# A change to a kernel

A Trainium2 kernel in Tile. Each change is traced through the code before it is run; then its result is given, and at the end why.

## The inputs

From the reference program:

~~~python
kernel_name = 'mk_adaln_d2_jaxref_r8_4d150e'
~~~

The reference program's inputs, by name, type and shape:

~~~text
L0_attn_x: float32 [4, 1024, 128]
L0_attn_qkv_w: float32 [384, 128]
L0_attn_out_w: float32 [128, 128]
L0_attn_out_b: float32 [128]
L0_ffn_router_w: float32 [8, 128]
L0_ffn_expert_w1: float32 [8, 512, 128]
L0_ffn_expert_b1: float32 [8, 512]
L0_ffn_expert_w2: float32 [8, 128, 512]
L0_ffn_expert_b2: float32 [8, 128]
L0_c: float32 [4, 128]
L0_wmod: float32 [128, 768]
L1_attn_in_proj_w: float32 [384, 128]
L1_attn_in_proj_b: float32 [384]
L1_attn_out_proj_w: float32 [128, 128]
L1_attn_out_proj_b: float32 [128]
L1_attn_Qp_w: float32 [64, 128]
L1_attn_Qp_b: float32 [64]
L1_attn_Kp_w: float32 [64, 128]
L1_attn_Kp_b: float32 [64]
L1_attn_Vp_w: float32 [128, 128]
L1_attn_Vp_b: float32 [128]
L1_attn_lam: float32 []
L1_attn_ff1_w: float32 [512, 128]
L1_attn_ff1_b: float32 [512]
L1_attn_ff2_w: float32 [128, 512]
L1_attn_ff2_b: float32 [128]
L1_attn_ln1_g: float32 [128]
L1_attn_ln1_b: float32 [128]
L1_attn_ln2_g: float32 [128]
L1_attn_ln2_b: float32 [128]
L1_ffn_Wr: float32 [128, 8]
L1_ffn_W1: float32 [8, 128, 512]
L1_ffn_b1: float32 [8, 512]
L1_ffn_W2: float32 [8, 512, 128]
L1_ffn_b2: float32 [8, 128]
L1_c: float32 [4, 128]
L1_wmod: float32 [128, 768]
~~~

## The kernel

This version passes the check below. Parts that the changes do not touch are left out, as marked.

~~~python
import math
from contextlib import ExitStack
import concourse.bass as bass
import concourse.tile as tile
from concourse import mybir
from concourse.masks import make_causal_mask, make_identity, make_upper_triangular
from concourse._compat import with_exitstack
F32 = mybir.dt.float32
AF = mybir.ActivationFunctionType
ALU = mybir.AluOpType
AX = mybir.AxisListType
PSUM = bass.MemoryType.PSUM
P = 128
B, T, C = 4, 1024, 128
NT = T // P
NH = T // 512
E, FF, NK = 8, 512, 4
H, DH, R = 16, 8, 64
G = 4
KK = int(T * 0.2)
CAP = int(T / E * 1.25)
PLACES = (384, CAP)
PARTS = (3, 2)
FAR = 65536.0
EPS = 1e-5
MASKED = -3.0e38
KEY_MIN, KEY_PAD, KEY_CHOSEN = -88.0, -1000.0, -2000.0
SEEK, AIM, DEV = 5, KK - 8, 0.8532
MID = float(T - (AIM + KK))
WIDE, STAY = 0.5, 0.85
ROWS = ["out_b", "vp_b", "ff2_b", "ln1_g", "ln1_b", "ln2_g", "ln2_b"]
@with_exitstack
def kernel_body(ctx: ExitStack, tc: tile.TileContext, a: dict, out: bass.AP):
    nc = tc.nc
    const = ctx.enter_context(tc.tile_pool(name="const", bufs=1))
    small = ctx.enter_context(tc.tile_pool(name="small", bufs=2))
    early_ctx = ExitStack()
    early = early_ctx.enter_context(tc.tile_pool(name="early", bufs=1))
    def load(name, shape, src, eng, pool=const):
        t = pool.tile(shape, F32, name=name)
        eng.dma_start(out=t, in_=src)
        return t
    x = const.tile([P, B, NT, C], F32, name="x")
# ... lines 44 to 68 left out
    o_w = const.tile([P, C], F32, name="o_w")
# ... lines 70 to 85 left out
    ident = const.tile([P, P], F32, name="ident")
    make_identity(nc, ident)
    causal = early.tile([P, P], F32, name="causal")
    make_causal_mask(nc, causal, mask_val=MASKED)
    earlier = const.tile([P, P], F32, name="earlier")
    make_upper_triangular(nc, earlier, diag=False)
    ones = const.tile([P, P], F32, name="ones")
    nc.gpsimd.memset(ones, 1.0)
    mhalf = const.tile([P, NT], F32, name="mhalf")
    nc.gpsimd.memset(mhalf, -0.5)
    halves = const.tile([P, NT], F32, name="halves")
    nc.gpsimd.memset(halves, 0.5)
    place = const.tile([P, 4, 8], F32, name="place")
# ... lines 99 to 101 left out
    for l in range(2):
        base.append(const.tile([P, E], F32, name=f"base{l}"))
        for e in range(E):
            nc.vector.memset(base[l][:, e : e + 1], float(e * PLACES[l] + 1))
    zero = early.tile([P, 256], F32, name="zero")
# ... lines 107 to 109 left out
    flags = const.tile([P, 2, B, NT], F32, name="flags")
    nc.vector.memset(flags, 0.0)
    ninth = const.tile([P, 1], F32, name="ninth")
# ... lines 113 to 116 left out
    sig = const.tile([P, 1], F32, name="sig")
# ... lines 118 to 120 left out
    osig = const.tile([P, 1], F32, name="osig")
# ... lines 122 to 124 left out
    with tc.tile_pool(name="mod", bufs=2) as mp, tc.tile_pool(
        name="mod_ps", bufs=2, space=PSUM
    ) as mps:
        for l in range(2):
            wm = mp.tile([P, 6 * C], F32, name="wm")
            nc.sync.dma_start(out=wm, in_=a[f"wmod{l}"])
            sg = mp.tile([P, B], F32, name="sg")
            nc.scalar.activation(sg, cT[l], AF.Sigmoid)
            sc = mp.tile([P, B], F32, name="sc")
            nc.vector.tensor_mul(sc, sg, cT[l])
            pc = mps.tile([P, 6, B], F32, name="pc")
# ... lines 136 to 139 left out
            cl = const.tile([P, 6, B], F32, name=f"cols{l}")
            nc.vector.tensor_copy(cl, pc)
            for k in (1, 4):
                nc.vector.tensor_scalar_add(cl[:, k, :], cl[:, k, :], 1.0)
            cols.append(cl)
            br = (const if l else early).tile([P, B, 4 if l else 2, C], F32, name=f"brow{l}")
            for b in range(B):
                scb = mp.tile([P, P], F32, name="scb")
                nc.vector.tensor_copy(scb, sc[:, b : b + 1].to_broadcast([P, P]))
                pr = mps.tile([P, 2, 512], F32, name="pr")
# ... lines 150 to 153 left out
                for slot, src in ((0, pr[:, 0, 256:384]), (1, pr[:, 1, 128:256])):
                    sgn = mp.tile([P, C], F32, name="sgn")
                    nc.vector.tensor_scalar(sgn, src, 0.0, 2.0, ALU.is_ge, ALU.mult)
                    ab = mp.tile([P, C], F32, name="ab")
# ... lines 158 to 162 left out
                if l:
                    nc.vector.tensor_copy(br[:, b, 2, :], pr[:, 0, 0:128])
                    nc.vector.tensor_scalar_add(br[:, b, 3, :], pr[:, 0, 128:256], 1.0)
            brow.append(br)
    brow0 = tc.dram_tile([P, B * 2 * C], F32, name="brow0_")
    nc.sync.dma_start(out=brow0[:], in_=brow[0].rearrange("p b s c -> p (b s c)"))
    def expert_weights(l, wpool):
        w1 = wpool.tile([P, E, FF], F32, tag="w1", name=f"w1_{l}")
        w2 = wpool.tile([P, E, NK, C], F32, tag="w2", name=f"w2_{l}")
        for e in range(E):
            if l == 0:
                nc.sync.dma_start(out=w1[:, e], in_=a["w1_0"][:, e])
                nc.sync.dma_start(out=w2[:, e], in_=a["w2_0"][:, e])
            else:
                nc.sync.dma_start(out=w1[:, e], in_=a["w1_1"][e])
                nc.sync.dma_start(
                    out=w2[:, e], in_=a["w2_1"][e].rearrange("(k p) c -> p k c", p=P)
                )
        return w1, w2
    def run(*parts):
        for part in parts:
            for _ in part:
                pass
    def normalized(dst, src, name):
        n = src.shape[1]
        st = small.tile([P, n, 6], F32, tag="ln_st", name=f"st_{name}")
        mv = small.tile([P, n, 2], F32, tag="ln_mv", name=f"mv_{name}")
# ... lines 190 to 195 left out
        ve = small.tile([P, n], F32, tag="ln_ve", name=f"ve_{name}")
        nc.vector.tensor_scalar_add(ve, mv[:, :, 1], EPS)
        rs = small.tile([P, n], F32, tag="ln_rs", name=f"rs_{name}")
# ... lines 199 to 204 left out
    free = {e: 0.0 for e in "PADG"}
    def spend(*ops, after=None):
        t = free["P"] if after is None else after
        for e, us in ops:
            if e == "-":
                t += us
            else:
                t = free[e] = max(free[e], t) + us
            t += 0.1
        return t
    class Part:
        def __init__(self, pieces, count=1, first=-1.0, last=-1.0, after=None):
            self.pieces, self.count, self.first, self.last = pieces, count, first, last
            self.after = after
            self.done, self.ready, self.wants, self.over = 0, 0.0, "", False
        def fits(self):
            t = free["P"]
            return not (
                self.over
                or self.ready > t
                or (self.after is not None and not self.after.over)
                or ("A" in self.wants and free["A"] > t + 1.35)
                or ("D" in self.wants and free["D"] > t + 1.5)
                or ("G" in self.wants and free["G"] > t + 1.0)
            )
        def go(self):
            said = next(self.pieces, None)
            if said is None:
                self.over = True
                return
            self.wants, *ops = said
            self.ready = spend(*ops)
            if "!" in self.wants:
                self.ready = 0.0
            self.done += 1
        def finish(self):
            while not self.over:
                self.go()
        def lag(self, at):
            if self.last < 0:
                return 1000.0
            return (at - self.first) / (self.last - self.first) * self.count - self.done
    def drain(parts):
        while any(not p.over for p in parts):
            now = next((p for p in parts if p.fits()), None)
            if now is None:
                free["P"] += 0.2
            else:
                now.go()
    def half(h):
        return slice(h * 512, (h + 1) * 512)
    def fours(h):
        return slice(4 * h, 4 * h + 4)
    def normal(dst, src, name):
        mv = small.tile([P, NT, 2], F32, tag=f"mv_{name[:2]}", name=f"mv_{name}")
        bn = small.tile([P, NT, 6], F32, tag=f"st_{name[:2]}", name=f"st_{name}")
# ... lines 261 to 266 left out
        rs = small.tile([P, NT], F32, tag=f"rs_{name[:2]}", name=f"rs_{name}")
# ... lines 268 to 270 left out
        nb = small.tile([P, NT], F32, tag=f"nb_{name[:2]}", name=f"nb_{name}")
        nc.vector.scalar_tensor_tensor(nb, mv[:, :, 0], -1.0, rs, ALU.mult, ALU.mult)
        for i in range(NT):
# ... lines 274 to 277 left out
            if i % 4 == 3:
                yield "A", ("D", 0.2 if i < 4 else 0.0), ("A", 1.15)
    def by_gpsimd(op, t, r):
        for h in range(NH):
            op(t[:, fours(h), :], t[:, fours(h), :], r(h))
    def rows_of(r, n=NT):
        return r.unsqueeze(1).to_broadcast([P, n, C])
    def transposed(dst, src, ps, name, scale=None, shift=None):
        for h in range(NH):
            pt = ps.tile([P, 4, P], F32, tag="ms", name=f"pt_{name}{h}")
            for k in range(4):
                nc.tensor.transpose(pt[:, k, :], src[:, 4 * h + k, :], ident)
            d = dst[:, h * 512 : (h + 1) * 512]
            s = pt.rearrange("p k t -> p (k t)")
            if scale is None:
                nc.scalar.copy(d, s)
            else:
                nc.scalar.activation(d, s, AF.Identity, bias=shift, scale=scale)
    def routed(l, b, hT, wgt, wgtT, pool, ps, places=None):
        pl = ps.tile([P, NT, E], F32, tag="ms", name=f"pl{l}{b}")
# ... lines 298 to 301 left out
        def new(tag, shape):
            return pool.tile(shape, F32, tag=tag, name=f"{tag}_{l}{b}")
        def wide(v):
            return v.unsqueeze(2).to_broadcast([P, NT, E])
# ... lines 306 to 334 left out
        if l == 0:
# ... lines 336 to 338 left out
            nc.vector.reciprocal(rd, s2)
        else:
            nc.vector.reciprocal(rd, z)
        yield "D", ("D", 1.1)
        pp = None
        if l == 1 or places is not None:
# ... lines 345 to 349 left out
            pp = ps.tile([P, NT, E], F32, tag="ms", name=f"pp{b}")
# ... lines 351 to 357 left out
        nc.vector.tensor_mul(wgt, sel_e, wide(rd))
        if places is not None:
            into, outof, both = places
            full = new("r_full", [P, NT, E])
# ... lines 362 to 387 left out
        for h in range(NH):
            pw = ps.tile([P, 4, P], F32, tag="ms", name=f"pw{l}{b}{h}")
# ... lines 390 to 395 left out
    def experts(l, w1, w2, act, run=""):
        with tc.tile_pool(name=f"ffn{l}{run}", bufs=2) as fp, tc.tile_pool(
            name=f"ffn_ps{l}{run}", bufs=2, space=PSUM
        ) as ps, tc.tile_pool(name=f"ffn_ps1{l}{run}", bufs=1, space=PSUM) as ps1:
            hTs, wgts, wgtTs = [], [], []
            for b in range(B):
                xn = fp.tile([P, NT, C], F32, tag="xn", name=f"xn{l}{b}")
                normalized(xn, x[:, b], f"f{l}{b}")
                hT = fp.tile([P, T], F32, tag="hT", bufs=B, name=f"hT{l}{b}")
# ... lines 405 to 408 left out
                wgt = fp.tile([P, NT, E], F32, tag="wgt", bufs=B, name=f"wgt{l}{b}")
                wgtT = fp.tile([E, T], F32, tag="wgtT", bufs=B, name=f"wgtT{l}{b}")
                for _ in routed(l, b, hT, wgt, wgtT, fp, ps):
                    pass
                hTs.append(hT)
                wgts.append(wgt)
                wgtTs.append(wgtT)
            def up(b, h, e):
                hid = fp.tile([P, NK, 512], F32, tag="hid", bufs=3, name=f"hid{l}{b}{h}{e}")
                for k in range(NK):
                    ph = ps.tile([P, 512], F32, tag="ph", bufs=3, name=f"ph{l}{b}{h}{e}{k}")
                    nc.tensor.matmul(
                        ph, lhsT=w1[:, e, k * P : (k + 1) * P],
                        rhs=hTs[b][:, h * 512 : (h + 1) * 512], start=True, stop=True,
                    )
                    nc.scalar.activation(
                        hid[:, k, :], ph, act, bias=b1[l][:, e * NK + k : e * NK + k + 1]
                    )
                return hid
            def down(b, h, e, hid, acc):
                py = ps.tile([P, 4, C], F32, tag="py", name=f"py{l}{b}{h}{e}")
                for i in range(4):
                    for k in range(NK):
                        nc.tensor.matmul(
                            py[:, i, :], lhsT=hid[:, k, i * P : (i + 1) * P],
                            rhs=w2[:, e, k, :], start=(k == 0), stop=(k == NK - 1),
                        )
                for i in range(4):
# ... lines 437 to 440 left out
            def begin(b, h):
                acc = fp.tile([P, 4, C], F32, tag="acc", name=f"acc{l}{b}{h}")
                pb = ps1.tile([P, 4, C], F32, tag="pb", name=f"pb{l}{b}{h}")
                for i in range(4):
                    t0 = (4 * h + i) * P
                    nc.tensor.matmul(
                        pb[:, i, :], lhsT=wgtTs[b][:, t0 : t0 + P], rhs=b2[l],
                        start=True, stop=True,
                    )
                nc.vector.tensor_copy(acc, pb)
                return acc
            def end(b, h, acc):
                xs = x[:, b, 4 * h : 4 * h + 4, :]
                nc.gpsimd.tensor_mul(acc, acc, rows_of(brow[l][:, b, 1, :], 4))
                nc.gpsimd.tensor_add(xs, xs, acc)
                if l == 1:
                    t0 = b * T + h * 512
                    nc.sync.dma_start(
                        out=out[t0 : t0 + 512].rearrange("(i p) c -> p i c", p=P), in_=xs
                    )
# ... lines 461 to 473 left out
    def empty(l):
        for b in range(B):
            n = E * PLACES[l] * C // (P * 256)
            nc.sync.dma_start(
                out=sent[l][b].rearrange("(p n r) c -> p n (r c)", p=P, n=n),
                in_=zero.unsqueeze(1).to_broadcast([P, n, 256]),
            )
    def dispatched(l, b, fp, ps):
        xn = fp.tile([P, NT, C], F32, tag="xn", name=f"xn{l}{b}")
        normalized(xn, x[:, b], f"f{l}{b}")
        yield
        hT = fp.tile([P, T], F32, tag="hTf", bufs=1, name=f"hT{l}{b}")
# ... lines 486 to 490 left out
        wgt = fp.tile([P, NT, E], F32, tag="wgt", name=f"wgt{l}{b}")
        into = fp.tile([P, NT, 2], mybir.dt.int32, tag="into", name=f"into{l}{b}")
        outof = fp.tile([P, NT, 2], mybir.dt.int32, tag="outof", bufs=3, name=f"outof{l}{b}")
        both = fp.tile([P, NT, 2], F32, tag="both", bufs=3, name=f"both{l}{b}")
# ... lines 495 to 508 left out
    def worked(l, b, w1, w2, b2r, act, fp, ps):
# ... lines 510 to 512 left out
        def up(e):
            got = fp.tile([P, m, C], F32, tag="got", bufs=3, name=f"got{l}{b}{e}")
# ... lines 515 to 518 left out
            pt = ps.tile([P, m, p], F32, tag="ms", name=f"ptg{l}{b}{e}")
            for i in range(m):
                nc.tensor.transpose(pt[:, i, :], got[:p, i, :], ident[:p, :p])
            hs = fp.tile([P, n], F32, tag="hs", name=f"hs{l}{b}{e}")
# ... lines 523 to 526 left out
            hid = fp.tile([P, NK, n], F32, tag="hid", name=f"hid{l}{b}{e}")
            for k in range(NK):
                ph = ps.tile([P, n], F32, tag="ph", name=f"ph{l}{b}{e}{k}")
# ... lines 530 to 536 left out
        def down(e):
            hid = hid_of.pop(e)
            py = ps.tile([P, m, C], F32, tag="ms", name=f"py{l}{b}{e}")
# ... lines 540 to 545 left out
            y = fp.tile([P, m, C], F32, tag="y", name=f"y{l}{b}{e}")
# ... lines 547 to 558 left out
    def gathered(l, b, fp):
        outof, both = told[l, b]
        for h in range(NH):
            acc = fp.tile([P, 4, C], F32, tag="acc", name=f"acc{l}{b}{h}")
            for i in range(4):
                ys = [fp.tile([P, C], F32, tag="ys", bufs=8, name=f"ys{l}{b}{h}{i}{k}") for k in range(2)]
# ... lines 565 to 591 left out
    def placed(l, act):
        with tc.tile_pool(name=f"w{l}", bufs=1) as wpool, tc.tile_pool(
            name=f"f{l}", bufs=2
        ) as fp, tc.tile_pool(name=f"f{l}_ps", bufs=4, space=PSUM) as ps:
            w1, w2 = expert_weights(l, wpool)
            b2r = wpool.tile([P, E, C], F32, name=f"b2r{l}")
            nc.scalar.dma_start(
                out=b2r,
                in_=a[f"b2_{l}"].rearrange("(o e) c -> o e c", o=1).to_broadcast([P, E, C]),
            )
            run(dispatched(l, 0, fp, ps))
            for b in range(B):
                if b + 1 < B:
                    run(dispatched(l, b + 1, fp, ps))
                run(worked(l, b, w1, w2, b2r, act, fp, ps))
                if b:
                    run(gathered(l, b - 1, fp))
            run(gathered(l, B - 1, fp))
    sent_by = {}
    def sent_out(b, xn, turn, fp, ps):
        yield from normal(xn, x[:, b], "f1")
        hT = turn()
        for h in range(NH):
            pt = ps.tile([P, 4, P], F32, tag="ms", name=f"ptf{b}{h}")
# ... lines 616 to 620 left out
            )
            yield "!" if h == 0 else "", ("P", 1.1), ("A", 0.7)
        wgt = fp.tile([P, NT, E], F32, tag="wgt", name=f"wgt1{b}")
        into = fp.tile([P, NT, 2], mybir.dt.int32, tag="into", name=f"into1{b}", bufs=2)
        outof = fp.tile([P, NT, 2], mybir.dt.int32, tag="outof", bufs=B, name=f"outof1{b}")
        both = fp.tile([P, NT, 2], F32, tag="both", bufs=B, name=f"both1{b}")
        yield from routed(1, b, hT, wgt, None, fp, ps, (into, outof, both))
        for i in range(NT):
            for k in range(2):
# ... lines 630 to 638 left out
                tc.add_to_no_dep_group(f"sent{b}", to.ins)
                sent_by.setdefault(b, []).append(to.ins)
            yield "", ("G", 2.1)
        told[1, b] = outof, both
    def worked_on(b, w1, w2, b2r, fp, psb, ps):
# ... lines 644 to 646 left out
        def load(e):
            gots[e] = fp.tile([P, m, C], F32, tag="got", bufs=4, name=f"got1{b}{e}")
# ... lines 649 to 652 left out
            for to in sent_by[b]:
                tc.add_manual_dep(
# ... lines 655 to 657 left out
                    ),
                    reason="a place that any of them may have filled",
                )
        def shift(e):
            pt = ps.tile([P, m, p], F32, tag="ms", name=f"ptg1{b}{e}")
            for i in range(m):
                nc.tensor.transpose(pt[:, i, :], gots[e][:p, i, :], ident[:p, :p])
            hss[e] = fp.tile([P, n], F32, tag="hs", name=f"hs1{b}{e}")
            nc.vector.tensor_scalar(
                hss[e], pt.rearrange("c m p -> c (m p)"), cols[1][:, 4, b : b + 1],
                cols[1][:, 3, b : b + 1], ALU.mult, ALU.add,
            )
        def up(e):
            ph = psb.tile([P, 2, 512], F32, tag="big", name=f"ph1{b}{e}")
            hids[e] = fp.tile([P, NK, n], F32, tag="hid", name=f"hid1{b}{e}")
            for k in range(NK):
                to = ph[:, k // 2, k % 2 * n : (k % 2 + 1) * n]
                nc.tensor.matmul(
                    to, lhsT=w1[:, e, k * P : (k + 1) * P], rhs=hss[e], start=True, stop=True
                )
            for k in range(NK):
# ... lines 679 to 682 left out
        def down(e):
            py = ps.tile([P, m, C], F32, tag="ms", name=f"py1{b}{e}")
            for i in range(m):
                for k in range(NK):
                    nc.tensor.matmul(
                        py[:p, i, :], lhsT=hids[e][:, k, i * p : (i + 1) * p],
                        rhs=w2[:, e, k, :], start=(k == 0), stop=(k == NK - 1),
                    )
            y = fp.tile([P, m, C], F32, tag="y", name=f"y1{b}{e}", bufs=3)
            nc.vector.tensor_tensor(y[:p], py[:p], rows_of(b2r[:, e, :], m)[:p], ALU.add)
            nc.sync.dma_start(
                out=done[1][b][e * n : (e + 1) * n].rearrange("(m p) c -> p m c", p=p),
# ... lines 695 to 712 left out
    def fetched(b, fp):
        outof, both = told[1, b]
        ys = {}
        for i in range(NT + 2):
            if i < NT:
                ys[i] = [fp.tile([P, C], F32, tag="ys", bufs=8, name=f"ys1{b}{i}{k}") for k in range(2)]
                for k, y in enumerate(ys[i]):
                    nc.gpsimd.indirect_dma_start(
                        out=y[:],
                        out_offset=None,
                        in_=done[1][b][:],
                        in_offset=bass.IndirectOffsetOnAxis(ap=outof[:, i, k : k + 1], axis=0),
                        bounds_check=E * CAP - 1,
                        oob_is_err=False,
                    )
                spend(("G", 2.1))
            if i >= 2:
                j = i - 2
                acc = fp.tile([P, C], F32, tag="acc", name=f"acc1{b}{j}", bufs=3)
                nc.scalar.mul(acc, ys[j][0], both[:, j, 0:1])
                nc.vector.scalar_tensor_tensor(
                    acc, ys[j][1], both[:, j, 1:2], acc, ALU.mult, ALU.add
                )
                nc.vector.tensor_tensor(acc, acc, brow[1][:, b, 1, :], ALU.mult)
                nc.vector.tensor_tensor(x[:, b, j, :], x[:, b, j, :], acc, ALU.add)
                if j % 4 == 3:
                    t0 = b * T + (j - 3) * P
                    nc.sync.dma_start(
                        out=out[t0 : t0 + 512].rearrange("(i p) c -> p i c", p=P),
                        in_=x[:, b, j - 3 : j + 1, :],
                    )
            yield "DG", ("-", 2.1), ("D", 1.0 if i >= 2 else 0.0)
    def feed_forward(end, send, psb, ps):
        with tc.tile_pool(name="w1", bufs=1) as wpool, tc.tile_pool(name="f1", bufs=2) as fp:
            w1, w2 = expert_weights(1, wpool)
            b2r = wpool.tile([P, E, C], F32, name="b2r1")
            nc.sync.dma_start(
                out=b2r,
                in_=a["b2_1"].rearrange("(o e) c -> o e c", o=1).to_broadcast([P, E, C]),
            )
            works, gets = [], []
            for b in range(B):
                works.append(
                    Part(worked_on(b, w1, w2, b2r, fp, psb, ps), after=works[-1] if b else None)
                )
                gets.append(Part(fetched(b, fp), after=works[b]))
            works[0].ready = free["P"] + 25.0
            works[B - 1].after = send
            drain([end, send, works[B - 1], gets[B - 1], *works[:-1], *gets[:-1]])
    empty(0)
    empty(1)
    with tc.tile_pool(name="a0", bufs=2) as ap, tc.tile_pool(
        name="a0_big", bufs=2, space=PSUM
    ) as psb, tc.tile_pool(name="a0_ps", bufs=2, space=PSUM) as ps:
        scale = 1.0 / math.sqrt(C)
        for b in range(B):
            xn = ap.tile([P, NT, C], F32, name="xn")
            normalized(xn, x[:, b], f"a0{b}")
            hT = ap.tile([P, T], F32, name="hT")
# ... lines 772 to 774 left out
            qT = ap.tile([P, T], F32, name="qT")
            kT = ap.tile([P, T], F32, name="kT")
            for s, dst in ((0, qT), (1, kT)):
                for h in range(NH):
                    cs = slice(h * 512, (h + 1) * 512)
                    pq = ps.tile([P, 512], F32, tag="ms", name="pq")
# ... lines 781 to 784 left out
            v = ap.tile([P, NT, C], F32, name="v")
            for h in range(NH):
                pv = ps.tile([P, 4, C], F32, tag="ms", name="pv")
# ... lines 788 to 794 left out
            def scores(qt):
                n = (qt + 1) * P
                pscr = psb.tile([P, T], F32, tag="scr", name="pscr")
# ... lines 798 to 804 left out
                nm = small.tile([P, 1], F32, name="nm0")
                nc.vector.tensor_reduce(nm, pscr[:, :n], AX.X, ALU.max, negate=True)
                nms = small.tile([P, 1], F32, name="nms0")
                nc.vector.tensor_scalar_mul(nms, nm, scale)
                pr = ap.tile([P, T], F32, name="pr")
                z = small.tile([P, 1], F32, name="z0")
# ... lines 811 to 813 left out
                rz = small.tile([P, 1], F32, name="rz0")
                nc.vector.reciprocal(rz, z)
                return qt, pr, rz
            def attend(qt, pr, rz):
                prT = ap.tile([P, NT, P], F32, name="prT")
                for k0 in range(0, qt + 1, 4):
                    k1 = min(qt + 1, k0 + 4)
                    pt = ps.tile([P, 4, P], F32, tag="tp", name="pt0")
                    for k in range(k0, k1):
                        nc.tensor.transpose(pt[:, k - k0, :], pr[:, k * P : (k + 1) * P], ident)
                    if k0:
                        nc.vector.tensor_copy(prT[:, k0:k1, :], pt[:, : k1 - k0, :])
                    else:
                        nc.scalar.copy(prT[:, k0:k1, :], pt[:, : k1 - k0, :])
                pa = ps.tile([P, P], F32, tag="ms", name="pa")
# ... lines 829 to 832 left out
                aT = ap.tile([P, P], F32, name="aT")
                nc.scalar.copy(aT, pa)
                po = ps.tile([P, C], F32, tag="ms", name="po")
                nc.tensor.matmul(po, lhsT=aT, rhs=out_w, start=True, stop=True)
                o = ap.tile([P, C], F32, name="o0")
# ... lines 838 to 841 left out
            for qt in range(NT):
                cur = scores(qt)
                if prev is not None:
                    attend(*prev)
                prev = cur
            attend(*prev)
    before = tc.dram_tile([B, P, NT * C], F32, name="before")
# ... lines 849 to 852 left out
    def attention(general):
        with tc.tile_pool(name=f"a1{general}", bufs=1) as ap, tc.tile_pool(
            name=f"a1_big{general}", bufs=2, space=PSUM
        ) as psb, tc.tile_pool(name=f"a1_ps{general}", bufs=3, space=PSUM) as ps, tc.tile_pool(
            name=f"a1_av{general}", bufs=1, space=PSUM
        ) as psa, ExitStack() as wp_ctx:
            wp = wp_ctx.enter_context(tc.tile_pool(name=f"a1w{general}", bufs=2))
            rscale = 1.0 / math.sqrt(R)
            v_first = [ap.tile([P, H, 32], F32, name=f"v_first{i}") for i in range(2)]
            v_more = [ap.tile([P, NT - 1, H, DH + 1], F32, name=f"v_more{i}") for i in range(2)]
            sVs = [ap.tile([P, NT, C + 1], F32, name=f"sV{i}") for i in range(2)]
            nmw = [ap.tile([P, 4, 4, 32], F32, name=f"nmw{i}") for i in range(2)]
# ... lines 865 to 871 left out
            def turned(dst, src):
                for h in range(NH):
                    pt = ps.tile([P, 4, P], F32, tag="ms", name="pt1")
                    for k in range(4):
                        nc.tensor.transpose(pt[:, k, :], src[:, 4 * h + k, :], ident)
                    nc.scalar.copy(dst[:, half(h)], pt.rearrange("p k t -> p (k t)"))
                    yield "!" if h == 0 else "", ("P", 1.1), ("A", 0.6)
            def project(b, g):
                while "hT" not in st[b]:
                    begins[b].go()
                hT = st[b]["hT"]
                qg = wp.tile([P, T], F32, tag="qg", name="qg")
                kg = wp.tile([P, T], F32, tag="kg", name="kg")
                for s, dst in ((0, qg), (1, kg)):
                    for h in range(NH):
                        pq = ps.tile([P, 512], F32, tag="ms", name="pqg")
                        nc.tensor.matmul(
                            pq, lhsT=in_w[:, s, g, :], rhs=hT[:, half(h)], start=True, stop=True
                        )
                        nc.scalar.activation(
                            dst[:, half(h)], pq, AF.Identity, bias=in_b[:, s, g : g + 1],
                            scale=1.0 if s else hscale,
                        )
                        yield "!", ("P", 1.05), ("A", 0.7)
                st[b]["qk", g] = qg, kg
            def begin(b):
                o = st[b] = {}
                if b >= 2:
                    ends[b - 2].finish()
                h_ = o["h_"] = ap.tile([P, NT, C], F32, tag="h_", bufs=3, name="h_")
                yield from normal(h_, x[:, b], f"a1{b}")
# ... lines 903 to 905 left out
                if b:
                    projects[b - 1, G - 1].finish()
                hT = o["hT"] = ap.tile([P, T], F32, tag="hT1", name="hT1")
                yield from turned(hT, h_)
                for h in range(NH):
                    pv = ps.tile([P, 4, C], F32, tag="ms", name="pvh")
# ... lines 912 to 918 left out
                    if h == 0:
# ... lines 920 to 925 left out
                        )
                    else:
                        nc.vector.tensor_tensor(
                            v_more[b % 2][:, 3:, :, :DH], pv,
                            vb.to_broadcast([P, 4, H, DH]), ALU.add,
                        )
                    yield "!", ("P", 1.1), ("D", 0.9)
                while b and "seen" not in st[b - 1]:
                    tops[b - 1, len(parts) - 1].go()
                sQ = o["sQ"] = ap.tile([R, T], F32, tag="sQ", name="sQ")
                sK = o["sK"] = ap.tile([R, T], F32, tag="sK", name="sK")
                for w, bias, dst in ((qp_w, qp_b, sQ), (kp_w, kp_b, sK)):
                    for h in range(NH):
                        pq = ps.tile([P, 512], F32, tag="ms", name="pq1")
# ... lines 940 to 942 left out
                for h in range(NH):
                    pv = ps.tile([P, 4, C], F32, tag="ms", name="pv1")
# ... lines 945 to 952 left out
                    yield "!", ("P", 1.1), ("D", 0.7)
                if not general:
                    if b >= 2:
                        sends[b - 2].finish()
                    yield from guessed(b)
            def guessed(b):
                o = st[b]
                hT, sQ = o["hT"], o["sQ"]
                pn = ps.tile([P, NT, R], F32, tag="ms", name="pkn")
# ... lines 962 to 966 left out
                kn = ap.tile([P, T], F32, tag="x1T", name="kn")[
# ... lines 968 to 972 left out
                pg = ps.tile([R, R + 1], F32, tag="ms", name="pg")
# ... lines 974 to 978 left out
                gram = small.tile([R, R + 1], F32, name="gram", bufs=1)
                nc.vector.tensor_scalar_mul(gram, pg, 1.0 / T)
                kb = small.tile([R, 2], F32, name="kb", bufs=1)
# ... lines 982 to 984 left out
                prod = ap.tile([P, T], F32, tag="x1T", name="prod")[:R]
                for h in range(NH):
                    pu = ps.tile([P, 512], F32, tag="ms", name="pu")
# ... lines 988 to 992 left out
                pe = ps.tile([P, NT, 3], F32, tag="ms", name="pe")
# ... lines 994 to 1001 left out
                mo = small.tile([P, NT, 3], F32, name="mo", bufs=1)
                nc.vector.tensor_copy(mo, pe)
                sd = small.tile([P, NT], F32, name="sd", bufs=1)
# ... lines 1005 to 1009 left out
                guess = o["guess"] = small.tile([P, NT, 3], F32, name="guess", bufs=2)
# ... lines 1011 to 1018 left out
            def looked_at(b, qt, ex, z):
                o = st[b]
                pk = psb.tile([P, T], F32, tag="big", name="pk")
# ... lines 1022 to 1026 left out
                nm = small.tile([P, 1], F32, name="nm1")
                nc.vector.tensor_reduce(nm, pk, AX.X, ALU.max, negate=True)
                nms = small.tile([P, 1], F32, name="nms1")
# ... lines 1030 to 1032 left out
            def row_tile(name, **kw):
                return wp.tile([P, T], F32, tag="exq", bufs=8, name=name)
            def rest_tile(name):
                return wp.tile([P, T + 8], F32, tag="lfq", name=name)
            def ended(b, qt, ex, z):
                if "sp" not in st[b]:
                    if b:
                        ends[b - 1].finish()
                    st[b]["sp"] = ap.tile([P, NT, C], F32, tag="sp", name="sp")
                exT = wp.tile([P, NT, P], F32, name="exT", bufs=1)
                for h in range(NH):
                    pt = ps.tile([P, 4, P], F32, tag="ms", name="ptk")
# ... lines 1045 to 1049 left out
                po = ps.tile([P, C + 1], F32, tag="ms", name="po1")
# ... lines 1051 to 1055 left out
                ro = small.tile([P, 1], F32, name="ro1")
# ... lines 1057 to 1061 left out
            def every(b):
                for qt in range(NT):
                    ex = row_tile("ex")
                    z = small.tile([P, 1], F32, name="z1")
                    looked_at(b, qt, ex, z)
                    if qt == NT - 1:
                        st[b]["seen"] = True
                    lf = rest_tile("lf")
                    nc.gpsimd.memset(lf[:, T:], -1.0)
                    yield "", ("P", 2.1), ("D", 1.4), ("A", 1.3)
                    for done_ in range(0, KK, 8):
                        src = lf[:, :T] if done_ else ex
                        top = small.tile([P, 8], F32, name="top")
                        nc.vector.max(top, src)
                        n = min(8, KK - done_)
                        if n == 8:
                            nc.vector.match_replace(lf[:, :T], top, src, 0.0)
                        else:
                            nc.vector.memset(top[:, n:], -1.0)
                            nc.vector.match_replace(lf, top, lf, 0.0)
                        yield "", ("D", 2.5)
                    nc.vector.tensor_tensor(ex, ex, lf[:, :T], ALU.subtract)
                    yield from ended(b, qt, ex, z)
            def looked(b, four):
                def new(name, shape, dt=F32):
                    return small.tile(shape, dt, tag=f"{name}{four}", name=name)
# ... lines 1088 to 1093 left out
                for i, ex in enumerate(exs):
                    qt = 4 * four + i
                    nms = looked_at(b, qt, ex, z[:, i : i + 1])
                    nc.scalar.activation(
                        now[:, i, 0:1], guess[:, qt, 0:1], AF.Exp, bias=nms, scale=rscale
                    )
                    yield "AD", ("P", 2.1), ("D", 1.4), ("A", 1.6)
# ... lines 1101 to 1103 left out
                for t, k, n in ((low, 1, MID - WIDE * 574.0), (high, 2, MID + WIDE * 574.0)):
                    nc.vector.tensor_tensor(
                        t[:, :, 0], now[:, :, 0], guess[:, fs, k], ALU.mult
                    )
                    nc.vector.memset(t[:, :, 1:3], n)
                for step in range(SEEK):
                    for i, ex in enumerate(exs):
                        junk = wp.tile([P, T], mybir.dt.bfloat16, name="junk", bufs=1)
                        nc.scalar.activation(
                            junk, ex, AF.Sign, bias=now[:, i, 0:1], scale=-1.0,
                            accum_out=now[:, i, 1:2],
                        )
                        yield "A!" if i < 3 else "D", ("A", 1.35)
                    nc.vector.tensor_copy(now[:, :, 2], now[:, :, 1])
                    if step:
                        nc.vector.tensor_scalar(
                            ends_[:, :, :, 2], ends_[:, :, :, 2], STAY, MID * (1.0 - STAY),
                            ALU.mult, ALU.add,
                        )
                    count = now[:, :, 1:2].to_broadcast([P, 4, 3])
                    for t, op in ((low, ALU.is_le), (high, ALU.is_gt)):
                        side_ = new("side_", [P, 4, 3], mybir.dt.int32)
                        nc.vector.tensor_scalar(side_, count, MID, None, op)
                        nc.vector.copy_predicated(t, side_, now)
                    if step < SEEK - 1:
                        yield "D", ("D", 1.0)
# ... lines 1130 to 1136 left out
                        nc.vector.tensor_tensor(rg, rg, gap[:, :, 0], ALU.mult)
                        now = new("now", [P, 4, 3])
                        nc.vector.tensor_tensor(now[:, :, 0], low[:, :, 0], rg, ALU.subtract)
                        yield "A", ("D", 0.9)
                side_ = new("side_", [P, 4, 3], mybir.dt.int32)
# ... lines 1142 to 1147 left out
                for two in range(0, 4, 2):
# ... lines 1149 to 1151 left out
                    for i in range(2):
# ... lines 1153 to 1159 left out
                        nc.vector.max(best[:, i, :], lf[:, :T])
                        lfs.append(lf)
                        yield "D", ("D", 1.21)
                    pick = new("pick", [P, 2, 8])
# ... lines 1164 to 1187 left out
                    for i in range(2):
                        ex, lf = exs[two + i], lfs[i]
                        nc.vector.match_replace(lf, top[:, i, :], lf, 0.0)
                        for h in range(NH):
                            nc.gpsimd.tensor_tensor(
                                ex[:, half(h)], ex[:, half(h)], lf[:, half(h)], ALU.subtract
                            )
                        yield "D", ("D", 1.6 if i == 0 else 1.3), ("G", 2.5)
                for i, ex in enumerate(exs):
                    yield from ended(b, 4 * four + i, ex, z[:, i : i + 1])
            urgent = []
            def need(b, g):
                if ("qk", g) not in st[b]:
                    projects[b, g].finish()
                return st[b]["qk", g]
            def shifted(b, g, h, mx):
# ... lines 1204 to 1206 left out
                pt = ps.tile([P, 4, P], F32, tag="ms", name="ptm")
# ... lines 1208 to 1211 left out
                qa = wp.tile([P, 512], F32, name="qa")
# ... lines 1213 to 1217 left out
            def maxima(b, g, h):
                if g == 0:
                    begins[b].finish()
                qg, kg = need(b, g)
                mx = small.tile([P, 4, 4, 2], F32, name="mxh")
                for q in range(4):
                    t0 = (4 * h + q) * P
                    for kh in range(2):
                        for j0 in (2, 0):
                            pm = psb.tile([P, 2, 512], F32, tag="big", name="pm")
# ... lines 1228 to 1236 left out
                            if (q, kh, j0) == (3, 1, 0):
                                shifts[b, g, h] = Part(shifted(b, g, h, mx))
                                urgent.append(shifts[b, g, h])
                            yield
            def weighed(b, g, h, k, j):
                js = slice(32 * j, 32 * j + 32)
                pw = ps.tile([P, 512], F32, tag="ms", name="pw")
                nc.tensor.matmul(
                    pw, lhsT=st[b]["qk", g][1][js, k * P : (k + 1) * P],
                    rhs=qas[b, g, h][js, :], start=True, stop=True,
                )
                nc.scalar.activation(prs[b, g, h, k][:, j, :], pw, AF.Exp)
            def values(b, g, h, k):
                if k == 0:
                    pavs[b, g, h] = psa.tile([P, 512], F32, tag="av", name="pav")
                pav = pavs[b, g, h]
                pr = prs.pop((b, g, h, k))
                for j in range(4):
                    if k:
                        v = v_more[b % 2][:, k - 1, 4 * g + j, :]
                        to = pav[32 * j : 32 * j + DH + 1, :]
                    else:
                        v = v_first[b % 2][:, 4 * g + j, :]
                        to = pav[32 * j : 32 * j + 32, :]
                    nc.tensor.matmul(
                        to, lhsT=v, rhs=pr[:, j, :], start=(k == 0), stop=(k == NT - 1)
                    )
                if k == NT - 1:
                    raw = wp.tile([P, 512], F32, name="raw")
                    nc.scalar.copy(raw, pavs.pop((b, g, h)))
                    urgent.append(Part(divided(b, g, h, raw)))
                    urgent[-1].ready = spend(("A", 0.6))
            def divided(b, g, h, raw):
                if (g, h) == (0, 0):
                    st[b]["cn"] = ap.tile([P, NT, G, 4, DH], F32, tag="cn", name="cn")
                pr = ps.tile([P, 4, P], F32, tag="ms", name="pr")
# ... lines 1273 to 1275 left out
                rden = small.tile([P, 4, 4, 1], F32, name="rden")
# ... lines 1277 to 1282 left out
            def end(b):
# ... lines 1284 to 1286 left out
                by_gpsimd(nc.gpsimd.tensor_add, h_, lambda _: rows_of(o_b, 4))
                by_gpsimd(nc.gpsimd.tensor_add, sp, lambda h: h_[:, fours(h), :])
                yield "!", ("G", 5.0)
                ctxT = ap.tile([P, T], F32, tag="x1T", name="ctxT")
                yield from turned(ctxT, cn)
                for h in range(NH):
                    pdn = ps.tile([P, 4, C], F32, tag="ms", name="pdn")
# ... lines 1294 to 1300 left out
                    nc.vector.scalar_tensor_tensor(ss, pdn, sig, ss, ALU.mult, ALU.add)
                    yield "!" if h == 0 else "D", ("P", 1.1), ("D", 0.8)
                x1 = h_
                yield from normal(x1, sp, f"l1{b}")
# ... lines 1305 to 1307 left out
                x1T = ap.tile([P, T], F32, tag="x1T", name="x1T")
                yield from turned(x1T, x1)
                by_gpsimd(nc.gpsimd.tensor_add, x1, lambda _: rows_of(row["ff2_b"], 4))
                spend(("G", 2.5))
                for q in range(4):
                    hid = ap.tile([P, NK, 256], F32, name="hid1")
                    for k0 in range(0, NK, 2):
                        ph = ps.tile([P, 2, 256], F32, tag="ms", name="ph1")
# ... lines 1316 to 1320 left out
                        for k in range(2):
# ... lines 1322 to 1324 left out
                            )
                        yield "!" if k0 == 0 else "", ("P", 1.1), ("A", 0.95)
                    pf = ps.tile([P, 2, C], F32, tag="ms", name="pf")
                    for i in range(2):
# ... lines 1329 to 1334 left out
                    nc.vector.tensor_tensor(xs, pf, xs, ALU.add)
                    yield "!" if q < 3 else "D", ("P", 1.8), ("D", 0.45)
                yield from normal(sp, x1, f"l2{b}")
                for t in (row["ln2_g"], row["ln2_b"], brow[1][:, b, 0, :]):
                    op = nc.gpsimd.tensor_add if t is row["ln2_b"] else nc.gpsimd.tensor_mul
                    by_gpsimd(op, sp, lambda _: rows_of(t, 4))
                    yield "", ("G", 2.5)
# ... lines 1342 to 1344 left out
            steps = [(*u, k) for u in units for k in range(NT)]
            per = len(steps) // B
            begins, ends, projects, tops, sends = {}, {}, {}, {}, {}
            def sends_of(b):
                def turn():
                    return ap.tile([P, T], F32, tag="x1T", name="hTf")
                yield from sent_out(b, st[b]["h_"], turn, ap, ps)
            for b in range(B):
                n = b * per
                begins[b] = Part(begin(b), 26, n - 31, n - 14)
                ends[b] = Part(end(b), 36, n + per, n + per + 30)
                sends[b] = Part(sends_of(b), 32, n + per + 30, n + per + 43, ends[b])
                for g in range(G):
                    projects[b, g] = Part(project(b, g), 4, n + 16 * g - 16, n + 16 * g - 12)
                if general:
                    parts = [Part(every(b), NT * 30, n, n + per - 1)]
                else:
                    parts = [
                        Part(looked(b, 0), 60, n, n + 42), Part(looked(b, 1), 60, n + 22, n + per - 1)
                    ]
                for f, part in enumerate(parts):
                    tops[b, f] = part
            sides = [*begins.values(), *projects.values(), *tops.values(), *ends.values()]
            if not general:
                sides += sends.values()
            qas, prs, pavs, shifts = {}, {}, {}, {}
            ahead = (x for u in units for x in maxima(*u))
            def between(n):
                for k in range(6):
                    may = [
                        p for p in urgent + sides
                        if p.first <= n and p.fits()
                    ]
                    most = max(may, key=lambda p: p.lag(n), default=None)
                    if most is None or most.lag(n) <= (0.0, 2.0, 4.0, 6.0, 8.0, 10.0)[k]:
                        return
                    most.go()
                    if most.over and most in urgent:
                        urgent.remove(most)
            def finish(parts):
                for part in list(parts):
                    part.finish()
                    if part in urgent:
                        urgent.remove(part)
            with tc.manual_schedule():
                begins[0].finish()
                for n in range(20):
                    next(ahead)
                    finish(urgent)
                last = [0.0, 0.0]
                for n, (b, g, h, k) in enumerate(steps):
                    if (b, g, h) not in qas:
                        finish([shifts[b, g, h]])
                    prs[b, g, h, k] = wp.tile([P, 4, 512], F32, name="prT")
                    for j0 in (0, 2):
                        free["P"] = max(free["P"], last[0])
                        weighed(b, g, h, k, j0)
                        weighed(b, g, h, k, j0 + 1)
                        next(ahead, None)
                        spend(("P", 1.05), ("D", 1.22))
                        last = [spend(("A", 0.6)), spend(("A", 0.6))]
                        if j0 == 0:
                            between(n)
                            if n:
                                values(*steps[n - 1])
                                spend(("P", 1.05))
                            if n % per == 0 and n:
                                for f in range(len(parts)):
                                    tops[b - 1, f].finish()
                                finish(urgent)
                        between(n)
                values(*steps[-1])
                for f in range(len(parts)):
                    tops[B - 1, f].finish()
                finish(urgent)
                wp_ctx.close()
                if general:
                    ends[B - 1].finish()
                else:
                    feed_forward(ends[B - 1], sends[B - 1], psb, ps)
    attention(0)
    again = const.tile([1, 1], mybir.dt.int32, name="again")
    with tc.tile_pool(name="fl", bufs=1) as fp, tc.tile_pool(
        name="fl_ps", bufs=1, space=PSUM
    ) as ps:
        worst = fp.tile([P, 1], F32, name="worst")
        nc.vector.tensor_reduce(worst, flags, AX.XYZ, ALU.max)
        nc.vector.tensor_scalar(worst, worst, 0.0, None, ALU.not_equal)
        pf = ps.tile([1, 1], F32, name="pfl")
        nc.tensor.matmul(pf, lhsT=worst, rhs=ones[:, 0:1], start=True, stop=True)
        nc.vector.tensor_scalar(again, pf, 0.5, None, ALU.is_gt)
    with tc.If(nc.values_load(again, min_val=0, max_val=1) > 0):
        for b in range(B):
            nc.sync.dma_start(out=x[:, b].rearrange("p i c -> p (i c)"), in_=before[b])
        with tc.tile_pool(name="w0g", bufs=1) as wpool:
            brow[0] = wpool.tile([P, B, 2, C], F32, name="brow0g")
            nc.sync.dma_start(out=brow[0].rearrange("p b s c -> p (b s c)"), in_=brow0[:])
            w1, w2 = expert_weights(0, wpool)
            experts(0, w1, w2, AF.Gelu, "g")
        attention(1)
        with tc.tile_pool(name="w1g", bufs=1) as wpool:
            w1, w2 = expert_weights(1, wpool)
            experts(1, w1, w2, AF.Relu, "g")
def _laid_out(i):
    import numpy as np
    f = {k: np.asarray(v) for k, v in i.items()}
    def heads(w):
        w = w.reshape(G, 4, DH, *w.shape[1:])
        p = np.zeros((G, 4, 32, *w.shape[3:]), w.dtype)
        p[:, :, :DH] = w
        return p.reshape(G, P, *w.shape[3:])
# ... lines 1456 to 1497 left out
def kernel(**inputs):
# ... lines 1499 to 1504 left out
    for name, v in _laid_out(inputs).items():
        arrays[f"in_{name}_dram"] = v
        args[name] = nc.dram_tensor(
            f"in_{name}_dram", v.shape, _mybir.dt.from_np(v.dtype), kind="ExternalInput"
        ).ap()
    out = nc.dram_tensor("out_0_dram", (B * T, C), F32, kind="ExternalOutput").ap()
# ... lines 1511 to 1515 left out
~~~

## The check

Each version is built for the chip and then run in the instruction-level simulator with its race detector on. The run must end, and the outputs must be finite and agree with the reference within bounds. A version can fail by a data race, a semaphore race, a deadlock, NaN or inf, wrong values, a read of memory that it has not written, or a refusal by the build. The simulator fills memory that was never written with NaN and refuses most reads of bytes that still belong to an earlier tile. Tile gives a tile its slot at its first write; tiles of one tag take their slots in the order in which the code first writes them, while other ready work may be reordered; a deadlock over slots is found when the kernel is built. The race detector takes semaphore waits and drains, with what follows from them, as order. Queue order serves between TensorE's matmuls and transposes, except in the row-tile case below; on another engine it does not order a compute instruction's write after an earlier compute instruction's read, whatever the distance. It also counts as data races, when nothing orders them, two engines on one PSUM bank and 32-partition quadrant, reads included; two matmuls from different row tiles of one tiling mode into one bank and quadrant; and two Pool instructions in which different Q7 cores both read or both write the same 16 partitions, the cores being counted from each operand's start partition. A wait on an engine's compute instruction covers its earlier compute instructions. Most reads of SBUF or PSUM bytes last written under another tensor's name are refused, padding included.

## Change 1, to the kernel above

~~~diff
--- before.py
+++ after.py
@@ -213,16 +213,16 @@
             t += 0.1
         return t
     class Part:
-        def __init__(self, pieces, count=1, first=-1.0, last=-1.0, after=None):
+        def __init__(self, pieces, count=1, first=-1.0, last=-1.0, after=()):
             self.pieces, self.count, self.first, self.last = pieces, count, first, last
             self.after = after
             self.done, self.ready, self.wants, self.over = 0, 0.0, "", False
-        def fits(self):
+        def fits(self, slack=0.0):
             t = free["P"]
             return not (
                 self.over
-                or self.ready > t
-                or (self.after is not None and not self.after.over)
+                or self.ready > t + slack
+                or any(not p.over for p in self.after)
                 or ("A" in self.wants and free["A"] > t + 1.35)
                 or ("D" in self.wants and free["D"] > t + 1.5)
                 or ("G" in self.wants and free["G"] > t + 1.0)
@@ -233,7 +233,7 @@
                 self.over = True
                 return
             self.wants, *ops = said
-            self.ready = spend(*ops)
+            self.ready = spend(*ops, after=self.ready)
             if "!" in self.wants:
                 self.ready = 0.0
             self.done += 1
@@ -246,7 +246,7 @@
             return (at - self.first) / (self.last - self.first) * self.count - self.done
     def drain(parts):
         while any(not p.over for p in parts):
-            now = next((p for p in parts if p.fits()), None)
+            now = next((p for p in parts if p.fits(0.5)), None)
             if now is None:
                 free["P"] += 0.2
             else:
@@ -752,13 +752,11 @@
             )
             works, gets = [], []
             for b in range(B):
-                works.append(
-                    Part(worked_on(b, w1, w2, b2r, fp, psb, ps), after=works[-1] if b else None)
-                )
-                gets.append(Part(fetched(b, fp), after=works[b]))
+                works.append(Part(worked_on(b, w1, w2, b2r, fp, psb, ps), after=works[-1:]))
+                gets.append(Part(fetched(b, fp), after=[works[b], *gets[-1:]]))
             works[0].ready = free["P"] + 25.0
-            works[B - 1].after = send
-            drain([end, send, works[B - 1], gets[B - 1], *works[:-1], *gets[:-1]])
+            works[B - 1].after.append(send)
+            drain([end, send, works[B - 1], gets[B - 1], *gets[:-1], *works[:-1]])
     empty(0)
     empty(1)
     with tc.tile_pool(name="a0", bufs=2) as ap, tc.tile_pool(
@@ -1287,6 +1285,8 @@
                 by_gpsimd(nc.gpsimd.tensor_add, h_, lambda _: rows_of(o_b, 4))
                 by_gpsimd(nc.gpsimd.tensor_add, sp, lambda h: h_[:, fours(h), :])
                 yield "!", ("G", 5.0)
+                if b and not general:
+                    sends[b - 1].finish()
                 ctxT = ap.tile([P, T], F32, tag="x1T", name="ctxT")
                 yield from turned(ctxT, cn)
                 for h in range(NH):
@@ -1353,15 +1353,18 @@
                 n = b * per
                 begins[b] = Part(begin(b), 26, n - 31, n - 14)
                 ends[b] = Part(end(b), 36, n + per, n + per + 30)
-                sends[b] = Part(sends_of(b), 32, n + per + 30, n + per + 43, ends[b])
+                sends[b] = Part(sends_of(b), 32, n + per + 30, n + per + 43, [ends[b]])
                 for g in range(G):
                     projects[b, g] = Part(project(b, g), 4, n + 16 * g - 16, n + 16 * g - 12)
                 if general:
                     parts = [Part(every(b), NT * 30, n, n + per - 1)]
                 else:
                     parts = [
-                        Part(looked(b, 0), 60, n, n + 42), Part(looked(b, 1), 60, n + 22, n + per - 1)
+                        Part(looked(b, 0), 60, n, n + 42),
+                        Part(looked(b, 1), 60, n + 22, n + per - 1),
                     ]
+                    if b == B - 1:
+                        parts[1].first, parts[1].last = n + 12.0, n + 56.0
                 for f, part in enumerate(parts):
                     tops[b, f] = part
             sides = [*begins.values(), *projects.values(), *tops.values(), *ends.values()]
~~~

### Trace

**Step 1. The diff, hunk by hunk.**
- `Part.__init__`: `after` becomes a collection, default `()`. `fits` gains `slack` and tests every member.
- `Part.go`: `spend(*ops, after=self.ready)` in place of a start at `free["P"]`. Build-time cost model only.
- `drain`: calls `p.fits(0.5)`.
- `feed_forward`: `works` and `gets` get list predecessors; `works[B - 1]` keeps its earlier predecessor and gains `send`; gets come before works in the drain list. Touches emission order of `got`, `hs`, `hid`, `y`, `ys`, `acc`, PSUM `big` and `ms`.
- `end(b)`: `sends[b - 1].finish()` before `ctxT`, on tag `x1T` of pool `ap` (bufs=1).
- `sends[b]` gets `[ends[b]]`; for `b == B - 1` the second `looked` part has window n+12..n+56 instead of n+22..n+63. Touches tags `exq` (8), `lfq` (2), `exT` (1).

No new operand, shape, dtype or tile is created. Only emission order changes, so the question is what that order does to slots and to data.

**Step 2. Types of `after`.** `any(not p.over for p in self.after)` needs an iterable everywhere. The default is `()`. Constructor calls that pass it are `sends[b]` with `[ends[b]]`, `works` with `works[-1:]` and `gets` with `[works[b], *gets[-1:]]`. For b=0, `works[-1:]` is `[]`, a fresh list, so `works[B - 1].after.append(send)` alters only the last part's list: `[works[2], send]`. Neither `.append` on a tuple nor iteration over a bare Part occurs.

**Step 3. Can `drain` spin for ever?** Predecessors: send after end; works 0→1→2→3, with 3 also after send; gets[b] after works[b] and gets[b-1]. That graph has no cycle. A blocked turn runs `free["P"] += 0.2`, and every `ready` is finite: `works[0].ready = free["P"] + 25.0` fades after at most 125 idle turns. With `after=self.ready`, a part whose ready was reset to 0.0 yields `max(free[e], 0.0) + us`, still finite. The loop ends.

**Step 4. Does the cost model reach the emitted code?** `free` and `ready` decide only which generator advances. The new start value can put a D or A charge earlier than `free["P"]`, so parts fit more often; the main loop's `spend(("P", 1.05), ("D", 1.22))` still pulls D past P. Within `between`, a part still needs positive lag. Data dependencies are traced by Tile in the order that arises. One thing that order can break is a slot whose new tile is written before the old tile's last access is emitted.

**Step 5. `x1T`, one slot.** Users: `kn` and `prod` in `guessed(b)`, `ctxT` and `x1T` in `end(b)`, `hTf` in `sends[b]`.
- `sends[b-1]` against `end(b)`: the added finish precedes `ctxT`'s first write, so `hTf` has all its reads emitted.
- `sends[b-2]` against `guessed(b)`: `sends[b - 2].finish()` stands before `yield from guessed(b)`.
- `end(b-2)` against `guessed(b)`: `ends[b - 2].finish()` opens `begin(b)`.
- `guessed(b+1)` against `end(b)`: 64 steps per b, `ahead` is 20 pieces in front and advances two per step, 16 pieces per unit. Unit 8(b+1) is reached about step 64(b+1)-10, where `maxima` runs `begins[b + 1].finish()`. `ends[b].first` is 64(b+1). So `begin` is over first.
- `sends[b]` against `end(b)`: its predecessor list, or callers that come after.
For b=3, `end(3)` runs in `drain` and finishes `sends[2]` if anything remains. This slot is closed.

**Step 6. Re-entry and a premature send.** Could `sends[b - 1].finish()` call a generator already running? `sends_of` advances no other Part in its printed lines, so `end` cannot be entered from it. Could `sends[b-1]` be finished before `ends[b-1]`? `end(b)` uses `sp` of b, created in `ended` after `ends[b - 1].finish()`. At step n=64(b+1) the first `between` sees lag 0 for `ends[b]`, which returns, and the next lines finish `tops`. With `general`, the test `not general` skips the call.

**Step 7. `h_`, three buffers.** `begin(3)` reuses the slot of b=0. `sends[0]` writes and reads that tile last. `begin(2)` already finishes `sends[0]` before `guessed(2)`, and `ends[1].finish()` now repeats it. No overlap.

**Step 8. The moved window of `looked(3, 1)`.** Here n=192. `exq`: `tops[2, f].finish()` releases the earlier four-plus-four rows by step 192; parts 0 and 1 of b=3 then hold 4+4=8 slots, the limit.
`lfq`: pieces before the first `lf` are 4 looks, 20 sign passes and 9 extra yields, 33. Part 0 at 60/42 pieces per step reaches 33 at step n+23.1. Part 1 at 60/44 reaches it at 12+24.2=n+36.2, when part 0 is due at about 52, beyond its visible `lf` pieces (8 plus any in left-out lines). A clash needs part 0 to trail by several pieces more than part 1; `between` takes the greatest lag among fitting parts, so that is unlikely, though not forbidden.

**Step 9. `exT`, one slot.** `ended` may yield between `exT`'s writes and reads (its inside is left out). Part 0 is due to finish at n+42. With four `ended` calls of 3 pieces, part 1 enters at piece 47, about step n+46.5. The old window put this at n+49 or later. Equal lag shifts both about alike. The margin is a few steps. The deciding lines are left out, so no overlap is shown. Final finishes run part 0 before part 1. Per-four tags in `new` keep the small tiles apart.

**Step 10. Drain's new order.** `ys` holds three i's of two, 6 of 8 slots; `acc` uses 3. Serial `gets` prevents two streams from mixing in these tags. `works` runs serially too, a tighter order on `got` and `y`. A gather is emitted only after `works[b].over`, so the writers of `done[1][b]` precede it and Tile adds the wait. `worked_on(3)` needs `sent_by[3]` and `fetched(3)` needs `told[1, 3]`, supplied because send is in the list of `works[3]`, which `gets[3]` follows. For b=2, `works[2]` follows two whole works after the 25 µs delay, while `sends[2]` is due from step 222 in the main loop.

**Step 11. Weighing.** The edits mostly add order. The riskiest access is the earlier `exT`/`lfq` use by `looked(3, 1)`; the lag rule `max(may, key=lambda p: p.lag(n))` and the staggered windows keep it behind part 0, not a hard guard. The likeliest failure would be a slot deadlock at build. The `x1T` addition is closed by `sends[b - 1].finish()`. The forecast is a pass, with that reservation.

Verdict before the run: it passes the check (chance of passing: 71 in 100).

### Result

The version passed the check.

## Why change 1 passed

A near version deadlocked:

~~~text
DeadlockException: Deadlock detected!
Tile hid130_16971 (needed by I-16976, InstActivation from kernel.py::679) is waiting for a slot of tag 'hid' of pool 'f1' (bufs=2); all of that tag's slots are held by hid125_16910, hid126_16943.
If the tiles on a line above must be live at the same time, raise bufs= for their tag or give some of them another tag.
  line 1514, in kernel: with _tile.TileContext(nc) as tc:
~~~

From that version to this one:

~~~diff
--- before.py
+++ after.py
@@ -214,5 +214,5 @@
         return t
     class Part:
-        def __init__(self, pieces, count=1, first=-1.0, last=-1.0, after=None):
+        def __init__(self, pieces, count=1, first=-1.0, last=-1.0, after=()):
             self.pieces, self.count, self.first, self.last = pieces, count, first, last
             self.after = after
@@ -223,5 +223,5 @@
                 self.over
                 or self.ready > t + slack
-                or (self.after is not None and not self.after.over)
+                or any(not p.over for p in self.after)
                 or ("A" in self.wants and free["A"] > t + 1.35)
                 or ("D" in self.wants and free["D"] > t + 1.5)
@@ -753,10 +753,8 @@
             works, gets = [], []
             for b in range(B):
-                works.append(
-                    Part(worked_on(b, w1, w2, b2r, fp, psb, ps), after=works[-1] if b else None)
-                )
-                gets.append(Part(fetched(b, fp), after=works[b]))
+                works.append(Part(worked_on(b, w1, w2, b2r, fp, psb, ps), after=works[-1:]))
+                gets.append(Part(fetched(b, fp), after=[works[b], *gets[-1:]]))
             works[0].ready = free["P"] + 25.0
-            works[B - 1].after = send
+            works[B - 1].after.append(send)
             drain([end, send, works[B - 1], gets[B - 1], *gets[:-1], *works[:-1]])
     empty(0)
@@ -1288,4 +1286,6 @@
                 by_gpsimd(nc.gpsimd.tensor_add, sp, lambda h: h_[:, fours(h), :])
                 yield "!", ("G", 5.0)
+                if b and not general:
+                    sends[b - 1].finish()
                 ctxT = ap.tile([P, T], F32, tag="x1T", name="ctxT")
                 yield from turned(ctxT, cn)
@@ -1354,5 +1354,5 @@
                 begins[b] = Part(begin(b), 26, n - 31, n - 14)
                 ends[b] = Part(end(b), 36, n + per, n + per + 30)
-                sends[b] = Part(sends_of(b), 32, n + per + 30, n + per + 43, ends[b])
+                sends[b] = Part(sends_of(b), 32, n + per + 30, n + per + 43, [ends[b]])
                 for g in range(G):
                     projects[b, g] = Part(project(b, g), 4, n + 16 * g - 16, n + 16 * g - 12)
~~~

The change could most easily have broken in `feed_forward`, where `hid` in pool `f1` has two slots and all four `worked_on` parts share it. The version keeps them serial: `after=works[-1:]` gives `works[B - 1]` the list `[works[2]]`, and `works[B - 1].after.append(send)` adds to it. `any(not p.over for p in self.after)` tests both.

The near version had `works[B - 1].after = send`, which replaced `works[2]`. Once `send` was over, the last work could be advanced while an earlier one was unfinished, and it stands ahead of `*works[:-1]` in the drain list. Works 0 to 2 were chained, so only the last work could mix with one of them. The message says `hid130` wants a slot of `hid` (bufs=2) while `hid125` and `hid126` hold both. The tiles are named `hid1{b}{e}`, so the waiting tile is that of b=3, e=0 and the holders are those of b=2, e=5 and e=6: `works[3]` had started while `works[2]` still held both slots.

The starting kernel has the same overwrite and passed. Likely its timing protected it: no slack, another start in `spend`, works before gets. No run separates these.

The rule, that a new tile of a tag waits while every slot is held, comes from the message. The added `sends[b - 1].finish()` and the serial gets guard other tags; their separate effect is not run.

On a chip. No chip run of this version is shown, and a pass in the simulator leaves that open.

The trace in hindsight. The forecast was right. Step 10 decided it, with "`works` runs serially too", resting on step 2's list `[works[2], send]`. It applied that to `got` and `y` and did not name `hid`, the two-slot tag that the near version blocked on; nor did it say that the old assignment dropped `works[2]`. Step 11 put the main risk at `exT`/`lfq` instead.

The recounts agree: 125 idle turns, 33 pieces before the first `lf`, steps n+23.1 and n+36.2, step 222 for `sends[2]`.

Steps 8 and 9 rested on left-out lines of `looked` and `ended`. The pass settles their doubt for this emitted order only: no slot deadlock on `lfq` or `exT` was found.

To carry over. When a build-time scheduler decides emission order, check whether assigning a predecessor replaces one already there, and count each tag's slots for the two streams that could then mix.
